# A change to a kernel

A Trainium2 kernel in Tile for eight cores. Each change is traced through the code before it is run; then its result is given, and at the end why.

## The inputs

From the reference program:

~~~python
kernel_name = 'mk_xattn_ffn_d1_seqx_r4_0c28ee'
~~~

The reference program's inputs, by name, type and shape, before any split over the cores:

~~~text
x: bfloat16 [8, 256, 256]
ctx_1024: bfloat16 [8, 256, 256]
L0_xattn_Wq: bfloat16 [256, 256]
L0_xattn_bq: bfloat16 [256]
L0_xattn_Wk: bfloat16 [256, 256]
L0_xattn_bk: bfloat16 [256]
L0_xattn_Wv: bfloat16 [256, 256]
L0_xattn_bv: bfloat16 [256]
L0_xattn_Wo: bfloat16 [256, 256]
L0_xattn_bo: bfloat16 [256]
L0_ffn_Wr: bfloat16 [8, 256]
L0_ffn_W1: bfloat16 [8, 1024, 256]
L0_ffn_b1: bfloat16 [8, 1024]
L0_ffn_W2: bfloat16 [8, 256, 1024]
L0_ffn_b2: bfloat16 [8, 256]
~~~

## The kernel

This version passes the check below.

~~~python
from concourse import mybir
from concourse.masks import make_identity
BF = mybir.dt.bfloat16
F32 = mybir.dt.float32
I32 = mybir.dt.int32
U32 = mybir.dt.uint32
A = mybir.AluOpType
AF = mybir.ActivationFunctionType
AX = mybir.AxisListType
E = mybir.EngineType
SAFE2 = 16.0 * 60.0 * 60.0
ALL = ("core_a", "core_b", "hbm")
def input_shard_spec():
    return {"x": (ALL, None, None), "ctx_1024": (ALL, None, None)}
def kernel(tc, ins, outs):
    nc = tc.nc
    out = outs[0]
    x = ins["x"][0]
    ctx = ins["ctx_1024"][0]
    Wq, Wk, Wv, Wo = (ins[f"L0_xattn_W{c}"][:, :] for c in "qkvo")
    bq, bv, bo = (ins[f"L0_xattn_b{c}"] for c in "qvo")
    Wr = ins["L0_ffn_Wr"][:, :]
    W1, b1 = ins["L0_ffn_W1"], ins["L0_ffn_b1"]
    W2, b2 = ins["L0_ffn_W2"], ins["L0_ffn_b2"]
    V, S, G, T = nc.vector, nc.scalar, nc.gpsimd, nc.tensor
    with (
        tc.sbuf_pool(name="const", bufs=1) as cp,
        tc.sbuf_pool(name="work", bufs=2) as wp,
        tc.psum_pool(name="ps", bufs=1) as pp,
        tc.manual_schedule(engines={E.PE, E.Activation, E.DVE, E.Pool}),
    ):
        BUFS = {"t": 3, "m": 1, "o": 1, "h": 2, "y": 1}
        def ps(tag, shape, dt, name):
            return pp.tile(shape, dt, name=name, tag=tag, bufs=BUFS[tag])
        ctxT = cp.tile([128, 2, 256], BF, name="ctxT")
        WvT = cp.tile([128, 2, 256], BF, name="WvT")
        WoT = cp.tile([128, 2, 256], BF, name="WoT")
        W1T = [cp.tile([128, 2, 1024], BF, name=f"W1T{e}") for e in range(8)]
        W2T = [cp.tile([128, 8, 256], BF, name=f"W2T{e}") for e in range(8)]
        xin = [cp.tile([128, 256], BF, name=f"xin{t}") for t in range(2)]
        Wqn = cp.tile([128, 2, 256], BF, name="Wqn")
        Wkn = cp.tile([128, 2, 256], BF, name="Wkn")
        Wrn = cp.tile([8, 256], BF, name="Wrn")
        b1n = cp.tile([64, 128], BF, name="b1n")
        b2n = cp.tile([8, 256], BF, name="b2n")
        bvo = cp.tile([1, 2, 256], BF, name="bvo")
        bpad = cp.tile([1, 16, 32], BF, name="bpad")
        ident = cp.tile([128, 128], BF, name="ident")
        r2 = "(t p) c -> p t c"
        S.dma_start(xin[0][:], x[0:128, :])
        S.dma_start(Wkn[:], Wk.rearrange(r2, p=128))
        S.dma_start(Wqn[:], Wq.rearrange(r2, p=128))
        S.dma_start(xin[1][:], x[128:256, :])
        nc.sync.dma_start_transpose(ctxT[:], ctx)
        nc.sync.dma_start_transpose(WvT[:], Wv)
        nc.sync.dma_start_transpose(WoT[:], Wo)
        for e in range(8):
            nc.sync.dma_start_transpose(W1T[e][:], W1[e])
            nc.sync.dma_start_transpose(W2T[e][:], W2[e])
        wz = cp.tile([128, 256], BF, name="wz")
        V.memset(wz[:], 0.0)
        make_identity(nc, ident[:])
        V.memset(bpad[:, :, 16:32], 0.0)
        G.dma_start(bpad[:, :, 0:16], bq[:].rearrange("(o h d) -> o h d", o=1, d=16))
        iota_i = cp.tile([128, 8], I32, name="iota_i")
        G.iota(iota_i[:], pattern=[[1, 8]], base=0, channel_multiplier=0)
        G.dma_start(bvo[:, 0, :], bv[:].unsqueeze(0))
        G.dma_start(bvo[:, 1, :], bo[:].unsqueeze(0))
        G.dma_start(Wrn[:], Wr)
        G.dma_start(b1n[:], b1[:, :].rearrange("e (t m) -> (e t) m", m=128))
        mhalf = cp.tile([128, 1], F32, name="mhalf")
        V.memset(mhalf[:], -0.5)
        ones = cp.tile([1, 256], BF, name="ones")
        V.memset(ones[:], 1.0)
        WkP = cp.tile([128, 2, 16, 32], BF, name="WkP")
        V.memset(WkP[:, :, :, 16:32], 0.0)
        WqP = cp.tile([128, 2, 16, 32], BF, name="WqP")
        V.memset(WqP[:, :, :, 16:32], 0.0)
        Vaug = cp.tile([128, 2, 16, 17], BF, name="Vaug")
        V.memset(Vaug[:, :, :, 16:17], 1.0)
        colones = cp.tile([128, 1], BF, name="colones")
        V.memset(colones[:], 1.0)
        blk = cp.tile([128, 4], BF, name="blk")
        V.memset(blk[:], 0.0)
        for j in range(4):
            V.memset(blk[32 * j : 32 * j + 32, j : j + 1], 1.0)
        identF = cp.tile([128, 128], F32, name="identF")
        V.tensor_copy(identF[:], ident[:])
        iota8 = cp.tile([128, 8], F32, name="iota8")
        V.tensor_copy(iota8[:], iota_i[:])
        dz = wp.tile([128, 1], F32, name="dz")
        S.copy(dz[:], mhalf[:])
        wu = ps("y", [128, 256], F32, "wu")
        for i in range(18):
            T.matmul(wu[:], wz[:, 0:128], wz[:], start=True, stop=True)
        def pad_tr(nat, nm):
            p = ps("t", [128, 2, 2, 128], BF, "p" + nm)
            for c in range(2):
                for o in range(2):
                    T.transpose(p[:, c, o, :], nat[:, o, c * 128 : c * 128 + 128], ident[:])
            return p
        def pad_copy(p, dst):
            v = [p[:, c].rearrange("p o (h d) -> p (o h) d", d=16) for c in range(2)]
            V.tensor_copy(dst[:, 0, :, 0:16], v[0])
            S.copy(dst[:, 1, :, 0:16], v[1])
        def wslice(w, c, g):
            return w[:, c, 4 * g : 4 * g + 4, :].rearrange("p a b -> p (a b)")
        def q_mm(o, t, g, last=True):
            T.matmul(o, bpad[:, 4 * g : 4 * g + 4, :].rearrange("o a b -> o (a b)"), ones[:, 0:128], start=True, stop=False)
            for c in range(2):
                T.matmul(o, wslice(WqP, c, g), xnT[t][:, c, :], start=False, stop=(last and c == 1))
        def ln_stats(src, nm):
            st = wp.tile([128, 6], F32, name="st" + nm)
            mv = wp.tile([128, 2], F32, name="mv" + nm)
            ve = wp.tile([128, 1], F32, name="ve" + nm)
            rs = wp.tile([128, 1], F32, name="rs" + nm)
            V.bn_stats(st[:], src[:])
            V.bn_aggr(mv[:], st[:])
            V.tensor_scalar(ve[:], mv[:, 1:2], 1e-5, None, op0=A.add)
            G.tensor_tensor(rs[:], ve[:], mhalf[:], op=A.pow)
            return mv, rs
        def ln_apply(dst, src, mv, rs):
            V.tensor_scalar(dst[:], src[:], mv[:, 0:1], rs[:, 0:1], op0=A.subtract, op1=A.mult)
        KT = cp.tile([128, 4, 256], BF, name="KT")
        xnT = [cp.tile([128, 2, 128], BF, name=f"xnT{t}") for t in range(2)]
        QT = [cp.tile([128, 4, 128], BF, name=f"QT{t}") for t in range(2)]
        xn = [cp.tile([128, 256], BF, name=f"xn{t}") for t in range(2)]
        def k_mm(gp):
            kp = ps("h", [128, 2, 256], F32, "kp")
            for i in range(2):
                for c in range(2):
                    T.matmul(kp[:, i, :], wslice(WkP, c, 2 * gp + i), ctxT[:, c, :], start=(c == 0), stop=(c == 1))
            return kp
        def x_tr(t):
            xp = ps("t", [128, 2, 128], BF, "xp")
            for c in range(2):
                T.transpose(xp[:, c, :], xn[t][:, c * 128 : c * 128 + 128], ident[:])
            return xp
        a0 = ln_stats(xin[0], "a0")
        pk = pad_tr(Wkn, "wk")
        pad_copy(pk, WkP)
        pq = pad_tr(Wqn, "wq")
        ln_apply(xn[0], xin[0], *a0)
        xp0 = x_tr(0)
        S.copy(xnT[0][:], xp0[:])
        pad_copy(pq, WqP)
        k0 = k_mm(0)
        V.tensor_copy(KT[:, 0:2, :], k0[:])
        k1 = k_mm(1)
        qp0 = [ps("y", [128, 2, 128], F32, "qp0"), ps("m", [128, 2, 128], F32, "qp1")]
        for gp in range(2):
            for i in range(2):
                q_mm(qp0[gp][:, i, :], 0, 2 * gp + i)
            if gp == 0:
                S.copy(QT[0][:, 0:2, :], qp0[0][:])
        V.tensor_copy(QT[0][:, 2:4, :], qp0[1][:])
        S.copy(KT[:, 2:4, :], k1[:])
        PT = [cp.tile([128, 16, 2, 128], BF, name=f"PT{t}") for t in range(2)]
        Ops = [None, None]
        def st_mm(dst, n, q):
            g0, j = 2 * (n // 4), n % 4
            r = slice(32 * j, 32 * j + 32)
            for i in range(2):
                for k in range(2):
                    T.matmul(dst[:, i, k, :], KT[r, g0 + i, k * 128 : k * 128 + 128], q[r, i, :], start=True, stop=True)
        def st(t, n):
            g0 = 2 * (n // 4)
            tp = ps("t", [128, 2, 2, 128], F32, "tp")
            st_mm(tp, n, QT[t][:, g0 : g0 + 2, :])
            return tp
        def ex(t, n, tp):
            h0 = 8 * (n // 4) + n % 4
            return S.activation(PT[t][:, h0 : h0 + 5 : 4, :, :], tp[:], AF.Exp, scale=0.25)
        def pv(t, n):
            h0 = 8 * (n // 4) + n % 4
            for h in (h0, h0 + 4):
                for k in range(2):
                    T.matmul(Ops[t][:, h, 0:17], PT[t][:, h, k, :], Vaug[:, k, h, :], start=(k == 0), stop=(k == 1))
        def true_max_attention(t):
            negI = wp.tile([128, 128], BF, name="negI")
            V.tensor_scalar(negI[:], ident[:], -1.0, None, op0=A.mult)
            onerow = wp.tile([128, 128], BF, name="onerow")
            V.memset(onerow[:], 1.0)
            stg = wp.tile([128, 4, 128], BF, name="stg")
            V.memset(stg[:], 0.0)
            for gp in range(2):
                g0 = 2 * gp
                for j in range(4):
                    sp = ps("h", [128, 2, 256], F32, "sp")
                    r = slice(32 * j, 32 * j + 32)
                    for i in range(2):
                        T.matmul(sp[:, i, :], QT[t][r, g0 + i, :], KT[r, g0 + i, :], start=True, stop=True)
                    V.tensor_reduce(stg[:, g0 : g0 + 2, 32 * j], sp[:], axis=AX.X, op=A.max)
                mT = ps("y", [128, 2, 128], F32, "mT")
                for i in range(2):
                    T.matmul(mT[:, i, :], stg[:, g0 + i, :], negI[:], start=True, stop=True)
                ms = wp.tile([128, 2, 128], BF, name="ms")
                V.tensor_copy(ms[:], mT[:])
                for j in range(4):
                    tp = ps("m", [128, 2, 2, 128], F32, "tpm")
                    r = slice(32 * j, 32 * j + 32)
                    for i in range(2):
                        for k in range(2):
                            T.matmul(tp[:, i, k, :], KT[r, g0 + i, k * 128 : k * 128 + 128], QT[t][r, g0 + i, :], start=True, stop=False)
                            T.matmul(tp[:, i, k, :], onerow[r, :], ms[r, i, :], start=False, stop=True)
                    ex(t, 4 * gp + j, tp)
                    pv(t, 4 * gp + j)
        tps = {}
        for n in range(2):
            tps[0, n] = st(0, n)
            ex(0, n, tps[0, n])
        a1 = ln_stats(xin[1], "a1")
        for k in range(2):
            vp = ps("h", [128, 256], F32, "vp")
            for c in range(2):
                T.matmul(vp[:], ctxT[:, c, k * 128 : k * 128 + 128], WvT[:, c, :], start=(c == 0), stop=(c == 1))
            V.tensor_copy(Vaug[:, k, :, 0:16], vp[:].rearrange("p (h d) -> p h d", d=16))
        tps[0, 2] = st(0, 2)
        ex(0, 2, tps[0, 2])
        ln_apply(xn[1], xin[1], *a1)
        Ops[0] = ps("o", [128, 16, 32], F32, "Ops0")
        pv(0, 0)
        tps[0, 3] = st(0, 3)
        ex(0, 3, tps[0, 3])
        xp1 = ps("m", [128, 2, 128], BF, "xp1")
        for c in range(2):
            T.transpose(xp1[:, c, :], xn[1][:, c * 128 : c * 128 + 128], ident[:])
        V.tensor_copy(xnT[1][:], xp1[:])
        KS = wp.tile([128, 4, 256], BF, name="KS")
        V.tensor_tensor(KS[:], KT[:], KT[:], op=A.mult)
        pv(0, 1)
        tps[0, 4] = st(0, 4)
        ex(0, 4, tps[0, 4])
        qp1 = ps("y", [128, 4, 128], F32, "qpB")
        for g in range(4):
            q_mm(qp1[:, g, :], 1, g)
        V.tensor_copy(QT[1][:], qp1[:])
        QS = [wp.tile([128, 4, 128], BF, name=f"QS{t}") for t in range(2)]
        for t in range(2):
            V.tensor_tensor(QS[t][:], QT[t][:], QT[t][:], op=A.mult)
        pv(0, 2)
        tps[0, 5] = st(0, 5)
        ex(0, 5, tps[0, 5])
        nrm = ps("m", [128, 4, 4, 4], F32, "nrm")
        for g in range(4):
            for k in range(2):
                T.matmul(nrm[:, k, g, :], KS[:, g, k * 128 : k * 128 + 128], blk[:], start=True, stop=True)
        for t in range(2):
            for g in range(4):
                T.matmul(nrm[:, 2 + t, g, :], QS[t][:, g, :], blk[:], start=True, stop=True)
        nm = wp.tile([128, 2], F32, name="nm")
        V.tensor_reduce(nm[:], nrm[:].rearrange("p (a b) g j -> p a (b g j)", a=2), axis=AX.X, op=A.max)
        pv(0, 3)
        tps[0, 6] = st(0, 6)
        ex(0, 6, tps[0, 6])
        nt = ps("m", [1, 2, 128], F32, "nt")
        for i in range(2):
            T.matmul(nt[:, i, :], nm[:, i : i + 1], identF[:], start=True, stop=True)
        n2 = wp.tile([1, 2], F32, name="n2")
        V.tensor_reduce(n2[:], nt[:], axis=AX.X, op=A.max)
        bnd = wp.tile([1, 1], F32, name="bnd")
        V.tensor_tensor(bnd[:], n2[:, 0:1], n2[:, 1:2], op=A.mult)
        flag = wp.tile([1, 1], I32, name="flag")
        V.tensor_scalar(flag[:], bnd[:], SAFE2, None, op0=A.is_gt)
        pv(0, 4)
        tps[0, 7] = st(0, 7)
        ex(0, 7, tps[0, 7])
        boX = cp.tile([1, 256], BF, name="boX")
        WrT = cp.tile([128, 2, 8], F32, name="WrT")
        b1T = cp.tile([128, 64], F32, name="b1T")
        cps = ps("h", [128, 2], F32, "cps")
        for c in range(2):
            T.matmul(cps[:, c : c + 1], bvo[:, 0, c * 128 : c * 128 + 128], ones[:, 0:1], start=True, stop=True)
        colb = wp.tile([128, 2], BF, name="colb")
        V.tensor_copy(colb[:], cps[:])
        wrp = ps("h", [128, 2, 8], BF, "wrp")
        for c in range(2):
            T.transpose(wrp[:, c, :], Wrn[:, c * 128 : c * 128 + 128], ident[0:8, 0:8])
        V.tensor_copy(WrT[:], wrp[:])
        b1p = ps("m", [128, 64], BF, "b1p")
        T.transpose(b1p[:], b1n[:], ident[0:64, 0:64])
        V.tensor_copy(b1T[:], b1p[:])
        G.dma_start(b2n[:], b2[:, :])
        pv(0, 5)
        tps[1, 0] = st(1, 0)
        bop = ps("h", [1, 256], F32, "bop")
        T.matmul(bop[:], colb[:, 0:1], WoT[:, 0, :], start=True, stop=False)
        T.matmul(bop[:], colb[:, 1:2], WoT[:, 1, :], start=False, stop=False)
        T.matmul(bop[:], ones[:, 0:1], bvo[:, 1, :], start=False, stop=True)
        V.tensor_copy(boX[:], bop[:])
        pv(0, 6)
        tps[1, 1] = st(1, 1)
        pv(0, 7)
        tps[1, 2] = st(1, 2)
        unsafe = nc.values_load(flag[0:1, 0:1], min_val=0, max_val=1, engines=[E.PE, E.DVE, E.Activation])
        with tc.If(unsafe != 0):
            true_max_attention(0)
        x1 = [cp.tile([128, 256], F32, name=f"x1{t}") for t in range(2)]
        x2 = [cp.tile([128, 256], F32, name=f"x2{t}") for t in range(2)]
        x2T = [cp.tile([128, 2, 128], BF, name=f"x2T{t}") for t in range(2)]
        x2F = [cp.tile([128, 2, 128], F32, name=f"x2F{t}") for t in range(2)]
        wgt = [cp.tile([128, 8], F32, name=f"wgt{t}") for t in range(2)]
        acc = [cp.tile([128, 256], F32, name=f"acc{t}") for t in range(2)]
        OT = [cp.tile([128, 2, 128], BF, name=f"OT{t}") for t in range(2)]
        On = [cp.tile([128, 256], BF, name=f"On{t}") for t in range(2)]
        def tail_norm(t):
            rec = wp.tile([128, 16], F32, name="rec")
            V.reciprocal(rec[:], Ops[t][:, :, 16])
            V.tensor_tensor(
                On[t][:].rearrange("p (h d) -> p h d", d=16),
                Ops[t][:, :, 0:16],
                rec[:].unsqueeze(2).to_broadcast([128, 16, 16]),
                op=A.mult,
            )
        def tail_tr(t):
            op_ = ps("m", [128, 2, 128], BF, "op_")
            for c in range(2):
                T.transpose(op_[:, c, :], On[t][:, c * 128 : c * 128 + 128], ident[:])
            V.tensor_copy(OT[t][:], op_[:])
        def tail_wo(t):
            xo = ps("m", [128, 256], F32, "xo")
            T.matmul(xo[:], ones[:, 0:128], boX[:], start=True, stop=False)
            for c in range(2):
                T.matmul(xo[:], OT[t][:, c, :], WoT[:, c, :], start=False, stop=(c == 1))
            V.tensor_tensor(x1[t][:], xo[:], xin[t][:], op=A.add)
            return ln_stats(x1[t], f"b{t}")
        def tail_x2(t):
            xp = ps("m", [128, 2, 128], F32, "xp2")
            for c in range(2):
                T.transpose(xp[:, c, :], x2[t][:, c * 128 : c * 128 + 128], identF[:])
            V.tensor_copy(x2T[t][:], xp[:])
            V.tensor_copy(x2F[t][:], xp[:])
        def route_a(t):
            lg = ps("m", [128, 8], F32, "lg")
            for c in range(2):
                T.matmul(lg[:], x2F[t][:, c, :], WrT[:, c, :], start=(c == 0), stop=(c == 1))
            sc = wp.tile([128, 8], F32, name="sc")
            m8 = wp.tile([128, 8], F32, name="m8")
            i8 = wp.tile([128, 8], U32, name="i8")
            V.tensor_copy(sc[:], lg[:])
            V.max(m8[:], sc[:])
            V.max_index(i8[:], m8[:], sc[:])
            d = wp.tile([128, 1], F32, name="d")
            V.tensor_tensor(d[:], m8[:, 1:2], m8[:, 0:1], op=A.subtract)
            fi = wp.tile([128, 2], F32, name="fi")
            V.tensor_copy(fi[:], i8[:, 0:2])
            return d, fi
        def route_b(t, d, fi):
            th = wp.tile([128, 1], F32, name="th")
            S.activation(th[:], d[:], AF.Tanh, scale=0.5)
            w12 = wp.tile([128, 2], F32, name="w12")
            V.tensor_scalar(w12[:, 0:1], th[:], -0.5, 0.5, op0=A.mult, op1=A.add)
            V.tensor_scalar(w12[:, 1:2], th[:], 0.5, 0.5, op0=A.mult, op1=A.add)
            oh = wp.tile([128, 2, 8], F32, name="oh")
            for k in range(2):
                V.tensor_scalar(oh[:, k, :], iota8[:], fi[:, k : k + 1], w12[:, k : k + 1], op0=A.is_equal, op1=A.mult)
            V.tensor_tensor(wgt[t][:], oh[:, 0, :], oh[:, 1, :], op=A.add)
            wgb = wp.tile([128, 8], BF, name=f"wgb{t}")
            V.tensor_copy(wgb[:], wgt[t][:])
            return wgb
        def route_c(t, wgb):
            wTp = ps("m", [8, 128], BF, "wTp")
            T.transpose(wTp[:], wgb[:], ident[:])
            wT = wp.tile([8, 128], BF, name="wT")
            V.tensor_copy(wT[:], wTp[:])
            return wT
        def route_d(t, wT):
            b2p = ps("m", [128, 256], F32, "b2p")
            T.matmul(b2p[:], wT[:], b2n[:], start=True, stop=True)
            V.tensor_tensor(acc[t][:], b2p[:], x1[t][:], op=A.add)
        def s1(n):
            tps[1, n] = st(1, n)
        def e1(n):
            ex(1, n, tps[1, n])
        tail_norm(0)
        e1(0)
        s1(3)
        e1(1)
        Ops[1] = ps("o", [128, 16, 32], F32, "Ops1")
        tail_tr(0)
        pv(1, 0)
        s1(4)
        e1(2)
        bq0 = tail_wo(0)
        pv(1, 1)
        s1(5)
        e1(3)
        pv(1, 2)
        s1(6)
        e1(4)
        pv(1, 3)
        s1(7)
        e1(5)
        e1(6)
        e1(7)
        for n in range(4, 8):
            pv(1, n)
        ln_apply(x2[0], x1[0], *bq0)
        with tc.If(unsafe != 0):
            true_max_attention(1)
        fin = [cp.tile([128, 256], BF, name=f"fin{t}") for t in range(2)]
        warm = wp.tile([128, 1], F32, name="warm")
        S.activation(warm[:], mhalf[:], AF.Gelu)
        def w1_half(t, e, hT, half):
            ph = ps("h", [128, 4, 128], F32, "ph")
            for i in range(4):
                m = 4 * half + i
                for c in range(2):
                    T.matmul(ph[:, i, :], W1T[e][:, c, m * 128 : m * 128 + 128], x2T[t][:, c, :], start=(c == 0), stop=(c == 1))
            if half == 0:
                for i in range(4):
                    S.activation(hT[:, i, :], ph[:, i, :], AF.Gelu, bias=b1T[:, e * 8 + i : e * 8 + i + 1])
            else:
                hb = wp.tile([128, 4, 128], F32, name="hb")
                V.tensor_tensor(hb[:], ph[:], b1T[:, e * 8 + 4 : e * 8 + 8].unsqueeze(2).to_broadcast([128, 4, 128]), op=A.add)
                S.activation(hT[:, 4:8, :], hb[:], AF.Gelu)
        def w2_mm(t, e, hT):
            py = ps("y", [128, 256], F32, "py")
            for m in range(8):
                T.matmul(py[:], hT[:, m, :], W2T[e][:, m, :], start=(m == 0), stop=(m == 7))
            return py
        def w2_acc(t, e, py, last):
            dst = fin if last else acc
            V.scalar_tensor_tensor(dst[t][:], py[:], wgt[t][:, e : e + 1], acc[t][:], op0=A.mult, op1=A.add)
        box = {}
        tail_x2(0)
        def f0():
            box["r0"] = route_a(0)
        def f1():
            box["wgb0"] = route_b(0, *box["r0"])
        def f2():
            tail_tr(1)
        def f3():
            box["wT0"] = route_c(0, box["wgb0"])
        def f4():
            box["b1"] = tail_wo(1)
        def f5():
            route_d(0, box["wT0"])
        def f6():
            ln_apply(x2[1], x1[1], *box["b1"])
        def f7():
            tail_x2(1)
        def f8():
            box["r1"] = route_a(1)
        def f9():
            box["wgb1"] = route_b(1, *box["r1"])
        def f10():
            box["wT1"] = route_c(1, box["wgb1"])
        def f11():
            route_d(1, box["wT1"])
        side = {
            (0, 0): [f0, lambda: tail_norm(1)],
            (0, 1): [f1, f2],
            (0, 2): [],
            (1, 0): [f3, f4],
            (1, 1): [f5],
            (1, 2): [],
            (2, 0): [f6],
            (2, 1): [f7],
            (3, 0): [f8],
            (3, 1): [f9],
            (4, 0): [f10],
            (4, 1): [f11],
        }
        order = [(0, 0), (0, 1), (0, 2), (0, 3), (1, 0), (1, 1), (1, 2), (1, 3), (0, 4), (0, 5), (1, 4), (0, 6), (0, 7), (1, 5), (1, 6), (1, 7)]
        prev = None
        for u, (t, e) in enumerate(order):
            hT = wp.tile([128, 8, 128], BF, name="hT")
            for half in range(2):
                w1_half(t, e, hT, half)
                for f in side.get((u, half), ()):
                    f()
            if prev is not None:
                py = w2_mm(*prev)
                w2_acc(prev[0], prev[1], py, prev[1] == 7)
            prev = (t, e, hT)
        py = w2_mm(*prev)
        w2_acc(1, 7, py, True)
        every = [cp.tile([128, 8, 256], BF, name=f"every{t}") for t in range(2)]
        ov = out[:, :, :].rearrange("r (t p) h -> t p r h", p=128)
        for t in range(2):
            G.tensor_copy(every[t][:, 0, 0:8], fin[0][:, 0:8])
        with tc.collective(replica_groups=[list(range(8))], shared_outs=[every[0][:], every[1][:]], sems=2) as cc:
            for t in range(2):
                cc.remote_dma_broadcast_einops(every[t][:], fin[t][:], remote_sem=cc.sems[t], repeat="R p f -> S p R f")
                cc.wait_inc(cc.sems[t], 16, acquire=[every[t][:]])
                nc.sync.dma_start(ov[t], every[t][:])
~~~

## The check

Each version is built for the chip and then run in the instruction-level simulator with its race detector on. The run must end, and the outputs must be finite and agree with the reference within bounds. A version can fail by a data race, a semaphore race, a deadlock, NaN or inf, wrong values, a read of memory that it has not written, or a refusal by the build. The simulator fills memory that was never written with NaN and refuses most reads of bytes that still belong to an earlier tile. Tile gives a tile its slot at its first write; tiles of one tag take their slots in the order in which the code first writes them, while other ready work may be reordered; a deadlock over slots is found when the kernel is built.

## Change 1, to the kernel above

~~~diff
--- before.py
+++ after.py
@@ -50,7 +50,6 @@
         S.dma_start(xin[0][:], x[0:128, :])
         S.dma_start(Wkn[:], Wk.rearrange(r2, p=128))
         S.dma_start(Wqn[:], Wq.rearrange(r2, p=128))
-        S.dma_start(xin[1][:], x[128:256, :])
         nc.sync.dma_start_transpose(ctxT[:], ctx)
         nc.sync.dma_start_transpose(WvT[:], Wv)
         nc.sync.dma_start_transpose(WoT[:], Wo)
@@ -64,6 +63,7 @@
         G.dma_start(bpad[:, :, 0:16], bq[:].rearrange("(o h d) -> o h d", o=1, d=16))
         iota_i = cp.tile([128, 8], I32, name="iota_i")
         G.iota(iota_i[:], pattern=[[1, 8]], base=0, channel_multiplier=0)
+        G.dma_start(xin[1][:], x[128:256, :])
         G.dma_start(bvo[:, 0, :], bv[:].unsqueeze(0))
         G.dma_start(bvo[:, 1, :], bo[:].unsqueeze(0))
         G.dma_start(Wrn[:], Wr)
@@ -90,19 +90,20 @@
         V.tensor_copy(iota8[:], iota_i[:])
         dz = wp.tile([128, 1], F32, name="dz")
         S.copy(dz[:], mhalf[:])
-        wu = ps("y", [128, 256], F32, "wu")
-        for i in range(18):
-            T.matmul(wu[:], wz[:, 0:128], wz[:], start=True, stop=True)
+        wu = ps("h", [128, 256], F32, "wu")
+        def warm_pe(n):
+            for _ in range(n):
+                T.matmul(wu[:], wz[:, 0:128], wz[:], start=True, stop=True)
+        warm_pe(14)
         def pad_tr(nat, nm):
             p = ps("t", [128, 2, 2, 128], BF, "p" + nm)
             for c in range(2):
                 for o in range(2):
                     T.transpose(p[:, c, o, :], nat[:, o, c * 128 : c * 128 + 128], ident[:])
             return p
-        def pad_copy(p, dst):
-            v = [p[:, c].rearrange("p o (h d) -> p (o h) d", d=16) for c in range(2)]
-            V.tensor_copy(dst[:, 0, :, 0:16], v[0])
-            S.copy(dst[:, 1, :, 0:16], v[1])
+        def pad_copy(p, dst, c, eng):
+            v = p[:, c].rearrange("p o (h d) -> p (o h) d", d=16)
+            (eng.copy if eng is S else eng.tensor_copy)(dst[:, c, :, 0:16], v)
         def wslice(w, c, g):
             return w[:, c, 4 * g : 4 * g + 4, :].rearrange("p a b -> p (a b)")
         def q_mm(o, t, g, last=True):
@@ -125,8 +126,10 @@
         xnT = [cp.tile([128, 2, 128], BF, name=f"xnT{t}") for t in range(2)]
         QT = [cp.tile([128, 4, 128], BF, name=f"QT{t}") for t in range(2)]
         xn = [cp.tile([128, 256], BF, name=f"xn{t}") for t in range(2)]
+        KS = cp.tile([128, 4, 256], BF, name="KS")
+        QS = [cp.tile([128, 4, 128], BF, name=f"QS{t}") for t in range(2)]
         def k_mm(gp):
-            kp = ps("h", [128, 2, 256], F32, "kp")
+            kp = ps("ht"[gp], [128, 2, 256], F32, "kp")
             for i in range(2):
                 for c in range(2):
                     T.matmul(kp[:, i, :], wslice(WkP, c, 2 * gp + i), ctxT[:, c, :], start=(c == 0), stop=(c == 1))
@@ -138,23 +141,27 @@
             return xp
         a0 = ln_stats(xin[0], "a0")
         pk = pad_tr(Wkn, "wk")
-        pad_copy(pk, WkP)
+        pad_copy(pk, WkP, 0, V)
+        pad_copy(pk, WkP, 1, S)
+        ln_apply(xn[0], xin[0], *a0)
+        a1 = ln_stats(xin[1], "a1")
+        k0 = k_mm(0)
+        S.copy(KT[:, 0:2, :], k0[:])
         pq = pad_tr(Wqn, "wq")
-        ln_apply(xn[0], xin[0], *a0)
         xp0 = x_tr(0)
-        S.copy(xnT[0][:], xp0[:])
-        pad_copy(pq, WqP)
-        k0 = k_mm(0)
-        V.tensor_copy(KT[:, 0:2, :], k0[:])
+        pad_copy(pq, WqP, 0, V)
+        V.tensor_copy(xnT[0][:], xp0[:])
+        pad_copy(pq, WqP, 1, V)
         k1 = k_mm(1)
-        qp0 = [ps("y", [128, 2, 128], F32, "qp0"), ps("m", [128, 2, 128], F32, "qp1")]
-        for gp in range(2):
-            for i in range(2):
-                q_mm(qp0[gp][:, i, :], 0, 2 * gp + i)
-            if gp == 0:
-                S.copy(QT[0][:, 0:2, :], qp0[0][:])
-        V.tensor_copy(QT[0][:, 2:4, :], qp0[1][:])
         S.copy(KT[:, 2:4, :], k1[:])
+        G.tensor_tensor(KS[:], KT[:], KT[:], op=A.mult)
+        def q_all(t):
+            for gp, tag in enumerate("ym"):
+                qp = ps(tag, [128, 2, 128], F32, f"qp{gp}")
+                for i in range(2):
+                    q_mm(qp[:, i, :], t, 2 * gp + i)
+                V.tensor_copy(QT[t][:, 2 * gp : 2 * gp + 2, :], qp[:])
+        q_all(0)
         PT = [cp.tile([128, 16, 2, 128], BF, name=f"PT{t}") for t in range(2)]
         Ops = [None, None]
         def st_mm(dst, n, q):
@@ -197,7 +204,7 @@
                 ms = wp.tile([128, 2, 128], BF, name="ms")
                 V.tensor_copy(ms[:], mT[:])
                 for j in range(4):
-                    tp = ps("m", [128, 2, 2, 128], F32, "tpm")
+                    tp = ps("t", [128, 2, 2, 128], F32, "tpm")
                     r = slice(32 * j, 32 * j + 32)
                     for i in range(2):
                         for k in range(2):
@@ -206,41 +213,31 @@
                     ex(t, 4 * gp + j, tp)
                     pv(t, 4 * gp + j)
         tps = {}
-        for n in range(2):
-            tps[0, n] = st(0, n)
-            ex(0, n, tps[0, n])
-        a1 = ln_stats(xin[1], "a1")
+        def se(t, n):
+            tps[t, n] = st(t, n)
+            ex(t, n, tps[t, n])
+        se(0, 0)
         for k in range(2):
-            vp = ps("h", [128, 256], F32, "vp")
+            vp = ps("hy"[k], [128, 256], F32, "vp")
             for c in range(2):
                 T.matmul(vp[:], ctxT[:, c, k * 128 : k * 128 + 128], WvT[:, c, :], start=(c == 0), stop=(c == 1))
             V.tensor_copy(Vaug[:, k, :, 0:16], vp[:].rearrange("p (h d) -> p h d", d=16))
-        tps[0, 2] = st(0, 2)
-        ex(0, 2, tps[0, 2])
+        se(0, 1)
         ln_apply(xn[1], xin[1], *a1)
+        se(0, 2)
         Ops[0] = ps("o", [128, 16, 32], F32, "Ops0")
-        pv(0, 0)
-        tps[0, 3] = st(0, 3)
-        ex(0, 3, tps[0, 3])
+        V.tensor_tensor(QS[0][:], QT[0][:], QT[0][:], op=A.mult)
         xp1 = ps("m", [128, 2, 128], BF, "xp1")
         for c in range(2):
             T.transpose(xp1[:, c, :], xn[1][:, c * 128 : c * 128 + 128], ident[:])
         V.tensor_copy(xnT[1][:], xp1[:])
-        KS = wp.tile([128, 4, 256], BF, name="KS")
-        V.tensor_tensor(KS[:], KT[:], KT[:], op=A.mult)
+        se(0, 3)
+        pv(0, 0)
+        q_all(1)
+        V.tensor_tensor(QS[1][:], QT[1][:], QT[1][:], op=A.mult)
+        se(0, 4)
         pv(0, 1)
-        tps[0, 4] = st(0, 4)
-        ex(0, 4, tps[0, 4])
-        qp1 = ps("y", [128, 4, 128], F32, "qpB")
-        for g in range(4):
-            q_mm(qp1[:, g, :], 1, g)
-        V.tensor_copy(QT[1][:], qp1[:])
-        QS = [wp.tile([128, 4, 128], BF, name=f"QS{t}") for t in range(2)]
-        for t in range(2):
-            V.tensor_tensor(QS[t][:], QT[t][:], QT[t][:], op=A.mult)
-        pv(0, 2)
-        tps[0, 5] = st(0, 5)
-        ex(0, 5, tps[0, 5])
+        warm_pe(2)
         nrm = ps("m", [128, 4, 4, 4], F32, "nrm")
         for g in range(4):
             for k in range(2):
@@ -248,23 +245,23 @@
         for t in range(2):
             for g in range(4):
                 T.matmul(nrm[:, 2 + t, g, :], QS[t][:, g, :], blk[:], start=True, stop=True)
-        nm = wp.tile([128, 2], F32, name="nm")
+        nm = wp.tile([128, 2], BF, name="nm")
         V.tensor_reduce(nm[:], nrm[:].rearrange("p (a b) g j -> p a (b g j)", a=2), axis=AX.X, op=A.max)
-        pv(0, 3)
-        tps[0, 6] = st(0, 6)
-        ex(0, 6, tps[0, 6])
+        se(0, 5)
+        pv(0, 2)
+        warm_pe(2)
         nt = ps("m", [1, 2, 128], F32, "nt")
         for i in range(2):
-            T.matmul(nt[:, i, :], nm[:, i : i + 1], identF[:], start=True, stop=True)
+            T.matmul(nt[:, i, :], nm[:, i : i + 1], ident[:], start=True, stop=True)
         n2 = wp.tile([1, 2], F32, name="n2")
         V.tensor_reduce(n2[:], nt[:], axis=AX.X, op=A.max)
         bnd = wp.tile([1, 1], F32, name="bnd")
         V.tensor_tensor(bnd[:], n2[:, 0:1], n2[:, 1:2], op=A.mult)
         flag = wp.tile([1, 1], I32, name="flag")
         V.tensor_scalar(flag[:], bnd[:], SAFE2, None, op0=A.is_gt)
-        pv(0, 4)
-        tps[0, 7] = st(0, 7)
-        ex(0, 7, tps[0, 7])
+        se(0, 6)
+        pv(0, 3)
+        warm_pe(2)
         boX = cp.tile([1, 256], BF, name="boX")
         WrT = cp.tile([128, 2, 8], F32, name="WrT")
         b1T = cp.tile([128, 64], F32, name="b1T")
@@ -277,21 +274,23 @@
         for c in range(2):
             T.transpose(wrp[:, c, :], Wrn[:, c * 128 : c * 128 + 128], ident[0:8, 0:8])
         V.tensor_copy(WrT[:], wrp[:])
+        se(0, 7)
+        pv(0, 4)
         b1p = ps("m", [128, 64], BF, "b1p")
         T.transpose(b1p[:], b1n[:], ident[0:64, 0:64])
         V.tensor_copy(b1T[:], b1p[:])
         G.dma_start(b2n[:], b2[:, :])
+        warm_pe(2)
+        tps[1, 0] = st(1, 0)
         pv(0, 5)
-        tps[1, 0] = st(1, 0)
         bop = ps("h", [1, 256], F32, "bop")
         T.matmul(bop[:], colb[:, 0:1], WoT[:, 0, :], start=True, stop=False)
         T.matmul(bop[:], colb[:, 1:2], WoT[:, 1, :], start=False, stop=False)
         T.matmul(bop[:], ones[:, 0:1], bvo[:, 1, :], start=False, stop=True)
         V.tensor_copy(boX[:], bop[:])
+        tps[1, 1] = st(1, 1)
         pv(0, 6)
-        tps[1, 1] = st(1, 1)
         pv(0, 7)
-        tps[1, 2] = st(1, 2)
         unsafe = nc.values_load(flag[0:1, 0:1], min_val=0, max_val=1, engines=[E.PE, E.DVE, E.Activation])
         with tc.If(unsafe != 0):
             true_max_attention(0)
@@ -372,37 +371,43 @@
             tps[1, n] = st(1, n)
         def e1(n):
             ex(1, n, tps[1, n])
+        e1(0)
+        e1(1)
         tail_norm(0)
-        e1(0)
+        s1(2)
+        e1(2)
         s1(3)
-        e1(1)
+        e1(3)
+        warm_pe(4)
+        tail_tr(0)
         Ops[1] = ps("o", [128, 16, 32], F32, "Ops1")
-        tail_tr(0)
         pv(1, 0)
         s1(4)
-        e1(2)
+        e1(4)
+        warm_pe(2)
         bq0 = tail_wo(0)
         pv(1, 1)
         s1(5)
-        e1(3)
+        e1(5)
         pv(1, 2)
+        warm_pe(2)
         s1(6)
-        e1(4)
+        e1(6)
         pv(1, 3)
+        warm_pe(3)
         s1(7)
-        e1(5)
-        e1(6)
         e1(7)
+        ln_apply(x2[0], x1[0], *bq0)
         for n in range(4, 8):
             pv(1, n)
-        ln_apply(x2[0], x1[0], *bq0)
+            warm_pe(2)
         with tc.If(unsafe != 0):
             true_max_attention(1)
         fin = [cp.tile([128, 256], BF, name=f"fin{t}") for t in range(2)]
         warm = wp.tile([128, 1], F32, name="warm")
         S.activation(warm[:], mhalf[:], AF.Gelu)
         def w1_half(t, e, hT, half):
-            ph = ps("h", [128, 4, 128], F32, "ph")
+            ph = ps("ht"[half], [128, 4, 128], F32, "ph")
             for i in range(4):
                 m = 4 * half + i
                 for c in range(2):
@@ -423,7 +428,9 @@
             dst = fin if last else acc
             V.scalar_tensor_tensor(dst[t][:], py[:], wgt[t][:, e : e + 1], acc[t][:], op0=A.mult, op1=A.add)
         box = {}
+        warm_pe(2)
         tail_x2(0)
+        warm_pe(3)
         def f0():
             box["r0"] = route_a(0)
         def f1():
@@ -463,19 +470,21 @@
             (4, 1): [f11],
         }
         order = [(0, 0), (0, 1), (0, 2), (0, 3), (1, 0), (1, 1), (1, 2), (1, 3), (0, 4), (0, 5), (1, 4), (0, 6), (0, 7), (1, 5), (1, 6), (1, 7)]
-        prev = None
+        hTs = []
+        def run_w2(u):
+            t, e = order[u]
+            w2_acc(t, e, w2_mm(t, e, hTs[u]), e == 7)
         for u, (t, e) in enumerate(order):
-            hT = wp.tile([128, 8, 128], BF, name="hT")
+            hTs.append(wp.tile([128, 8, 128], BF, name="hT", bufs=4))
             for half in range(2):
-                w1_half(t, e, hT, half)
+                w1_half(t, e, hTs[u], half)
                 for f in side.get((u, half), ()):
                     f()
-            if prev is not None:
-                py = w2_mm(*prev)
-                w2_acc(prev[0], prev[1], py, prev[1] == 7)
-            prev = (t, e, hT)
-        py = w2_mm(*prev)
-        w2_acc(1, 7, py, True)
+            if 1 <= u < 14:
+                run_w2(u - 1)
+        run_w2(13)
+        run_w2(14)
+        run_w2(15)
         every = [cp.tile([128, 8, 256], BF, name=f"every{t}") for t in range(2)]
         ov = out[:, :, :].rearrange("r (t p) h -> t p r h", p=128)
         for t in range(2):
~~~

### Trace

**1. Hunks in order.**
- The `xin[1]` load moves from the Activation queue to the Pool queue.
- `wu` moves from tag `y` to `h`. `warm_pe` wraps its matmul, with 14 calls early and more later. `pad_copy` takes one half and one engine.
- `KS` and `QS` move from `wp` to `cp`. `k_mm` uses `"ht"[gp]`.
- The K/Q prologue is reordered, `KS` is computed on Pool, and `q_all` uses tags `y` and `m`.
- `tpm` moves from `m` to `t`; `vp` uses `"hy"[k]`; `se` merges `st` and `ex`; xattn work is reordered.
- `nm` becomes BF and is multiplied by `ident`.
- `st(1, 2)` moves behind the first `If`; the tile-1 order changes.
- `ph` uses `"ht"[half]`; `hT` gets `bufs=4`; `run_w2` replaces the `prev` chain.

**2. Early loads and names.** `G.dma_start(xin[1][:], ...)` precedes the new early `ln_stats(xin[1], "a1")`, which writes `mva1` and `rsa1`. The load has no cast, so any issuing queue serves. The Pool `pow` operations for a0 and a1 follow the DMA issues, and none of those issues waits on them. `ln_apply(xn[1], xin[1], *a1)` comes later, and the tile dependency on the DMA covers its read of `xin[1]`. Every byte has a writer before its reader.

**3. Can `wu` starve tag `h`?** `h` has 2 slots. `wu` takes one at its first matmul and is last written by `warm_pe(3)` after `tail_x2(0)`, so its release cannot come sooner. One slot remains.
- `kp` for gp 0 takes it and is drained by `S.copy(KT[:, 0:2, :], k0[:])`.
- `vp` for k=0 follows and is drained by a V copy; then `cps`, `wrp` and `bop`, each drained by V before the next first write in the PE stream.
- No two of these need to be live together: `k1` went to `t`, and the second `vp` to `y`.
- In the `If` bodies each `sp` is reduced into `stg` before the next `sp`.

A strict rotation would put `vp` on the slot of `wu`; slots are drawn from the free ones, so the released slot of `kp` serves. No cycle forms.

**4. Tag `t`, 3 slots, early part.** First writes run `pk`, `pq`, `xp0`, `k1`, `tps[0,0]`. `k1` is the fourth and needs `pk` free: both halves of `pk` are copied before `k0` is even computed. `tps[0,0]` can take the slot of `xp0` or `pq`, whose copies on V precede; V's copy for c=1 waits only on PE work already done. `k1` holds 2×256×4 = 2048 bytes, one bank. After that each `tps[0,n]` is freed by its own `ex`, issued next on Activation.

**5. Tag `t` at the first `If`.** `tps[1,0]` and `tps[1,1]` are written and not yet read, since `e1(0)` and `e1(1)` sit after the `If`. Two slots are held. `tps[0,7]` was read by `ex(0, 7)` through `se(0, 7)`, so one slot is free for `tpm`. In each trip `tpm` is written, `ex` reads it, and the next trip takes that slot. Had `st(1, 2)` stayed in front, three would be held; the diff moves it behind as `s1(2)`. After the `If`, `s1(2)` takes the third slot, `s1(3)` needs `e1(0)`, `s1(4)` needs `e1(1)`, and so on to `s1(7)` needing `e1(4)`; each is earlier on Activation. By the second `If`, `e1(7)` has been issued, so `t` drains.

**6. Tags `y`, `m`, `o`.**
- `y`: `qp0`, `vp` (k=1), `qp0` again, `mT`, `py`.
- `m`: `qp1`, `xp1`, `qp1`, `nrm`, `nt`, `b1p`, then the tail tiles. Each has its V reader written before the next tile's first matmul. In `q_all(1)` the matmuls need `xnT[1]`, copied from `xp1`, which also frees `m`.
- `Ops1` waits on `tail_norm(0)`, which stands earlier on V and reads only `Ops[0]`. These waits point backward.

Banks total 3+1+1+2+1 = 8.

**7. New operands.** `G.tensor_tensor(KS[:], KT[:], KT[:], op=A.mult)` has SBUF operands only; the Trainium skill bars GpSimd from PSUM, not from this. Both KT halves are written by Activation copies before it. `nrm` reads `KS` across engines with a tile dependency. The `S.copy` of `k0` and `k1` reads PSUM, which Activation may do.

**8. Does a BF `nm` trip a low-precision check or spoil the flag?** The operation is a max, not a sum, and `V.tensor_reduce(stg[...], sp[...], op=A.max)` already reduces PSUM fp32 into a BF tile in the version that builds. The matmul now has both operands BF, `nm[:, i : i + 1]` against `ident`, into F32 `nt` of [1, 2, 128]. Rounding is below one percent of `bnd`; the threshold of 57600 corresponds to an exponent of about 60, far below fp32 overflow, so a flip near the threshold still leaves finite exponentials and the same normalised result.

**9. Warm matmuls and PSUM flags.** Each uses `start=True` and writes only the bank of `wu`. The Trainium skill confines the flag clearing to that bank, and live tiles do not share one, so the groups in `Ops` and `py` keep their bits. `wu` is never read. Its slot later goes to `ph`, whose first matmul of each group starts afresh.

**10. W1/W2 pipeline.** u=0 runs no W2; u=1 runs W2 of 0; u=13 runs 12; u=14 and 15 run none; then 13, 14 and 15 follow. All 16 run once. With four slots, `hT` of u=4 needs unit 0 (done at u=1), u=14 needs unit 10, and u=15 needs unit 11 (done at u=12). `ph` half 0 uses `h`, now two slots since `wu` is finished; half 1 uses `t`, three slots. `acc[0]` is set by `f5` in u=1 before `run_w2(0)`; `acc[1]` by `f11` in u=4 before unit 4 is accumulated at u=5. `x2T[1]` is written by `f7` at u=2, before u=4. Units 12 and 15, the last per tile, write `fin`.

**11. Space.** `hT` adds 2×2048 bytes per partition. `KS` saves 2048 and the two `QS` save 2048 together, since they lose their double buffers. The net growth is nil.

**12. Weighing.** No fault stands. The riskiest access is the long-lived `wu` in `h`; `kp = ps("ht"[gp], ...)`, `"hy"[k]` and the prompt drains keep one slot sufficient. Next is `tpm` in `t`, closed by moving `st(1, 2)` behind the `If`. The forecast is that the version passes.

Verdict before the run: it passes the check (chance of passing: 85 in 100).

### Result

The version deadlocked.

~~~text
concourse.bass_interp.DeadlockException: Deadlock detected!
Tile sp_484 (needed by I-477, BassTileConditionalBlock from kernel.py::295) is waiting for a slot of tag 'h' of pool 'ps' (bufs=2); only 1 of that tag's slots is held (by wu_195), but this control-flow block can't start until as many are free as its body uses.
If the tiles on a line above must be live at the same time, raise bufs= for their tag or give some of them another tag.
Core 0, ins I-654, InstActivation from kernel.py::180 deadlocked waiting for instruction I-477, BassTileConditionalBlock from kernel.py::295 to start in instruction I-654
Core 0, ins I-655, InstActivation from kernel.py::180 deadlocked waiting for instruction I-654, InstActivation from kernel.py::180 to start in instruction I-655
Core 0, ins I-657, InstReciprocal from kernel.py::307 deadlocked waiting for instruction I-532, InstMatmult from kernel.py::185 to complete in instruction I-657
Core 0, ins I-657, InstReciprocal from kernel.py::307 deadlocked waiting for instruction I-595, InstMatmult from kernel.py::185 to complete in instruction I-657
Core 0, ins I-657, InstReciprocal from kernel.py::307 deadlocked waiting for instruction I-
~~~

## Trying a fix

The message says that `sp_484` in the first `If` waits on `h`: `wu_195` holds one of 2 slots, and the block starts only when all slots that its body uses are free. The body writes eight `sp` tiles in `h`. The change moved the single `wu` from `y` to `h` and uses it up to `warm_pe(3)` after the second `If`, so neither `If` can start; the later Activation and reciprocal lines of the message wait behind it. One repair leaves no warm tile live across an `If`: one `wu` per `warm_pe` call keeps every warm matmul and needs no bank. The same slip likely stands in `t`: `tps[1, 0]` and `tps[1, 1]` hold 2 of 3 slots for `e1` calls behind the block, while eight `tpm` rotate there. Tag `m`, with one slot drained before both blocks, serves `tpm`.

~~~diff
--- before.py
+++ after.py
@@ -91,6 +91,6 @@
         dz = wp.tile([128, 1], F32, name="dz")
         S.copy(dz[:], mhalf[:])
-        wu = ps("h", [128, 256], F32, "wu")
         def warm_pe(n):
+            wu = ps("h", [128, 256], F32, "wu")
             for _ in range(n):
                 T.matmul(wu[:], wz[:, 0:128], wz[:], start=True, stop=True)
@@ -205,5 +205,5 @@
                 V.tensor_copy(ms[:], mT[:])
                 for j in range(4):
-                    tp = ps("t", [128, 2, 2, 128], F32, "tpm")
+                    tp = ps("m", [128, 2, 2, 128], F32, "tpm")
                     r = slice(32 * j, 32 * j + 32)
                     for i in range(2):
~~~

Each `wu` now ends with its own call, so both slots of `h` are free at both blocks. The body needs one slot each of `m` and `y`, both drained by then, and none of `t`. The new risk is that each warm call waits for a slot of `h`; every earlier tile there has its reader earlier in the code, so no cycle forms. PSUM stays at 8 banks. A value or race fault hidden by the deadlock remains possible. Chance of passing: 86 in 100.

The patched version passed the check.

The run confirms that the deadlock of `h` is gone; the patched version was not run on a chip. It cures the fault for the check. No run tested the move of `tpm` alone, so the cycle in `t` is not proven. Given up is the change's move of `tpm` to `t`; it is back in `m`, where the kernel before the change had it. "every earlier tile there has its reader" is false of `wu`, which nothing reads; its matmuls end it. Fresh `wu` tiles in `y` were another place, untried.

## Why change 1 failed

The rule that decides comes from the message: a conditional block cannot start until as many slots of a tag are free as the tiles first written in its body use. A tile that the body does not use, and whose last access the written order of `tc.manual_schedule` keeps behind the block, can never supply one of them, since that access in turn waits for the block.

Before the change `wu` was in `y` and was last written in the first warm loop, so both slots of `h` were free at each `If`. `tpm` was in `m`, so unread `tps` tiles in `t` did not matter to the block. The same rule would make `t` a second cycle if the eight `tpm` tiles use all three slots, which no run tested alone.

On a chip. The build stops while the instructions are being ordered, so no program exists and nothing reaches a chip.

The trace in hindsight. Step 3 failed. It saw that `wu` keeps its slot past `tail_x2(0)`, then closed with "In the `If` bodies each `sp` is reduced into `stg` before the next `sp`". That assumed that one free slot is enough for tiles inside a conditional, as it is for drained tiles in straight-line code. The `If` is scheduled as one unit, so `wu` being live across both `If` lines, beside eight `sp` tiles of a two-slot tag, was the thing to count.

Step 5 reasoned in the same way: "so one slot is free for `tpm`" treats one of three as enough, and took moving `st(1, 2)` behind the `If` as the remedy. No run tested that tag alone, but the count of slots that the body uses was missing there too. Step 12 repeats both as closed.

Step 1 says "14 calls early"; it is one call, `warm_pe(14)`, issuing 14 matmuls.

To carry over. When a change keeps a tile live across a `tc.If`, or retags tiles inside its body, compare for each tag the slots the body uses with those left free by the tiles that the body does not use itself, first written before the block and last accessed behind it. Do not count on prompt draining between tiles inside the body to lower that need.
